# A change to a kernel

A Trainium2 kernel in raw Bass. Each change is traced through the code before it is run; then its result is given, and at the end why.

## The inputs

From the reference program:

~~~python
kernel_name = 'mk_xattn_ffn_d2_seqx_r8_28faa9'
~~~

The reference program's inputs, by name, type and shape:

~~~text
x: float32 [4, 512, 128]
ctx_1024: float32 [4, 77, 128]
mask_BxSxS2_ik0: int32 [4, 512, 77]
L0_xattn_fm_w: float32 [8, 8]
L0_xattn_fm_b: float32 [8]
L0_xattn_fc_w: float32 [128, 256]
L0_xattn_fc_b: float32 [128]
L0_ffn_gate_W: float32 [128, 8]
L0_ffn_W1: float32 [8, 128, 64]
L0_ffn_b1: float32 [8, 64]
L0_ffn_W2: float32 [8, 64, 128]
L0_ffn_b2: float32 [8, 128]
L0_ffn_Ws1: float32 [128, 64]
L0_ffn_bs1: float32 [64]
L0_ffn_Ws2: float32 [64, 128]
L0_ffn_bs2: float32 [128]
L0_ffn_route_scale: float32 []
L1_xattn_Wq: float32 [128, 128]
L1_xattn_bq: float32 [128]
L1_xattn_Wk: float32 [128, 128]
L1_xattn_bk: float32 [128]
L1_xattn_Wv: float32 [128, 128]
L1_xattn_bv: float32 [128]
L1_xattn_Wo: float32 [128, 128]
L1_xattn_bo: float32 [128]
L1_ffn_gate_w: float32 [8, 128]
L1_ffn_gate_up_w: float32 [8, 1024, 128]
L1_ffn_down_w: float32 [8, 128, 512]
~~~

## The kernel

This version passes the check below. Parts that the changes do not touch are left out, as marked.

~~~python
from contextlib import ExitStack
import concourse.bass as bass
from concourse import mybir
F32 = mybir.dt.float32
F32R = mybir.dt.float32r
BF16 = mybir.dt.bfloat16
I32 = mybir.dt.int32
ALU = mybir.AluOpType
ACT = mybir.ActivationFunctionType
AX = mybir.AxisListType
P = 128
NB, SEQ, D = 4, 512, 128
NI = SEQ // P
KEYS = 77
HEADS, HD, FD = 16, 8, 16
HH = HEADS // 2
HK = HH * KEYS
NC = -(-HK // P)
E0, H0 = 8, 64
E1, F1 = 8, 512
EPS = 1e-5
BIG = 3.0e38
SCALE = float(D) ** -0.5
def chunk_rows(c):
    return min(P, HK - c * P)
def chunk_heads(c):
    first = c * P // KEYS
    last = (c * P + chunk_rows(c) - 1) // KEYS
    return first, last + 1
def two_layer_kernel(nc, A, out):
    with ExitStack() as ctx:
        def sem(name):
            return ctx.enter_context(nc.semaphore(name))
        def sb(name, shape, dt=F32, at=ctx):
            return at.enter_context(nc.sbuf_tensor(name, shape, dt))
        ps = ctx.enter_context(nc.psum_tensor("ps", [P, 8, 512], F32))
        bank = [ps[:, i, :] for i in range(8)]
        x = sb("x", [P, NB, NI, D])
        xb = sb("xb", [P, NB, NI, D])
        xn = sb("xn", [P, NB, NI, D])
        xnT = sb("xnT", [P, NB, SEQ])
# ... lines 42 to 44 left out
        ident = sb("ident", [P, P])
# ... lines 46 to 63 left out
        mask_i = sb("mask_i", [P, NB, NI * KEYS], I32)
# ... lines 65 to 68 left out
        iota8 = sb("iota8", [P, NI, E0])
        sel = sb("sel", [3 * HEADS, 2, NC * P], BF16)
        selG = sb("selG", [3 * E0, 4, P], BF16)
        selGt = sb("selGt", [3 * E0, 3, 4 * P], BF16)
        r_s = sb("r_s", [P, 2, NI, E0])
        r_a = sb("r_a", [P, 2, NI, E0])
        r_b = sb("r_b", [P, 2, NI, E0])
        r_o1 = sb("r_o1", [P, 2, NI, E0])
        r_o2 = sb("r_o2", [P, 2, NI, E0])
        r_m = sb("r_m", [P, 2, 6, NI])
        gate = sb("gate", [P, NB, NI, E0])
        l0 = ExitStack()
        ctx_tok = sb("ctx_tok", [KEYS, NB, D], at=l0)
        ctxT = sb("ctxT", [P, NB * KEYS], at=l0)
# ... lines 83 to 85 left out
        KT = sb("KT", [P, NB * KEYS], at=l0)
        VT = sb("VT", [P, NB * KEYS], at=l0)
# ... lines 88 to 103 left out
        nm = sb("nm", [P, 2, NI, 3, HEADS], BF16, at=l0)
        nmr = sb("nmr", [P, 2, NI, HEADS], at=l0)
        nmT = sb("nmT", [3 * HEADS, 2, SEQ], BF16, at=l0)
        early = ExitStack()
        kf = sb("kf", [P, 2, NB * KEYS], at=early)
        kfhi = sb("kfhi", [P, 2, NB * KEYS], F32R, at=early)
        kflo = sb("kflo", [P, 2, NB * KEYS], F32R, at=early)
# ... lines 111 to 115 left out
        on = sb("on", [P, NI, HEADS * FD], at=l0)
        onT = sb("onT", [P, NI, 2, P], at=l0)
        l0.close()
        hraw = sb("hraw", [P, 2, SEQ])
        hg = sb("hg", [P, 2, 4, SEQ])
        hs = sb("hs", [H0, 2, SEQ])
        g3 = sb("g3", [P, NB, NI, 3, E0], BF16)
        g3r = sb("g3r", [P, NB, NI, E0])
        gT3 = sb("gT3", [3 * E0, NB, SEQ], BF16)
        sc = sb("sc", [P, 2, NI, KEYS])
        scm = sb("scm", [P, 2, NI])
        pr = sb("pr", [P, 2, NI, KEYS])
        prT = sb("prT", [KEYS, 2, SEQ])
        srec = sb("srec", [P, 2, NI])
        upn = sb("upn", [P, E1, 8, D])
        dnn = sb("dnn", [P, E1, F1])
        upT = sb("upT", [P, E1, 2 * F1])
        dnT = sb("dnT", [P, E1, 4, D])
        gl = hraw
        hT = hg
        n_ld = [0]
        def load_sem(name):
            return sem("ld_" + name)
        ld_x = [load_sem(f"x{b}") for b in range(NB)]
        ld_ctx, ld_fm, ld_w, ld_small, ld_mask = (load_sem(n) for n in ("ctx", "fm", "w", "small", "mask"))
        ld_up = [load_sem(f"up{e}") for e in range(E1)]
        ld_dn = [load_sem(f"dn{e}") for e in range(E1)]
        stored = sem("stored")
        pool_ident, pool_const, pool_mask, pool_ind, pool_kb = (sem("pool_" + n) for n in ("ident", "const", "mask", "ind", "kb"))
# ... lines 145 to 150 left out
        dve_mv, dve_xn, pe_xT, xT_ready = sem("dve_mv"), sem("dve_xn"), sem("pe_xT"), sem("act_xT")
# ... lines 152 to 155 left out
        dve_x = sem("dve_x")
        pe_lg, act_lg, dve_g, pe_gT, dve_gT, pe_G, pe_h, act_h, dve_hg, pe_y = (
            sem(n) for n in ("pe_lg", "act_lg", "dve_g", "pe_gT", "dve_gT", "pe_G", "pe_h", "act_h", "dve_hg", "pe_y"))
        pe_s1, dve_s1, act_s1, pe_pT, act_pT, pe_o1 = (sem(n) for n in ("pe_s1", "dve_s1", "act_s1", "pe_pT", "act_pT", "pe_o1"))
        pe_upT, act_upT, dve_upT = sem("pe_upT"), sem("act_upT"), sem("dve_upT")
        pe_gu, act_gl, dve_hT, pe_dn, dve_acc = (sem(n) for n in ("pe_gu", "act_gl", "dve_hT", "pe_dn", "dve_acc"))
        x_dram = A["x"].rearrange("b (p i) d -> b p (i d)", i=NI)
        out_dram = out.rearrange("b (p i) d -> b p (i d)", i=NI)
        mask_dram = A["mask_BxSxS2_ik0"].rearrange("b (p i) k -> b p (i k)", i=NI)
        def row(name):
            return A[name].rearrange("(a n) -> a n", a=1)
        def col(name):
            return A[name].rearrange("(n a) -> n a", a=1)
        def everywhere(name, n=P):
            return A[name].partition_broadcast(n)
        block = ctx.enter_context(nc.Block())
        N_SMALL = 14
        N_FM = 2
        N_W = 9
        @block.sync
        def _(sp):
            sp.dma_start(ctx_tok[:, :, :], A["ctx_1024"].rearrange("b k d -> k b d")).then_inc(ld_ctx, 16)
            sp.dma_start(fm[:, 0:HD], A["L0_xattn_fm_w"]).then_inc(ld_fm, 16)
            sp.dma_start(fm[:, HD:HD + 1], col("L0_xattn_fm_b")).then_inc(ld_fm, 16)
            for b in range(NB):
                sp.dma_start(x[:, b, :, :].rearrange("p i d -> p (i d)"), x_dram[b]).then_inc(ld_x[b], 16)
            for n, name in enumerate(("Wq", "Wk", "Wv", "Wo")):
                sp.dma_start(wnat[:, n, :], A["L1_xattn_" + name]).then_inc(ld_w, 16)
            for n, name in enumerate(("bq", "bk", "bv")):
                sp.dma_start(bqkv[:, n:n + 1], col("L1_xattn_" + name)).then_inc(ld_w, 16)
            sp.dma_start(fcn[:, :, :], A["L0_xattn_fc_w"].rearrange("n (a f) -> n a f", a=2)).then_inc(ld_w, 16)
            sp.dma_start(gate1n[:, :], A["L1_ffn_gate_w"]).then_inc(ld_w, 16)
# ... lines 188 to 197 left out
            for t in range(3):
                sp.dma_start(b2[E0 * t:E0 * t + E0, :], A["L0_ffn_b2"]).then_inc(ld_small, 16)
            sp.dma_start(route_scale[:, :], A["L0_ffn_route_scale"].partition_broadcast(P)).then_inc(ld_small, 16)
            for b in range(NB):
                sp.dma_start(mask_i[:, b, :], mask_dram[b]).then_inc(ld_mask, 16)
            sp.wait_ge(pe_fc, NB)
            sp.wait_ge(dve_on, NB * NI)
            sp.wait_ge(act_onT, NB * NI)
            for e in range(E1):
                sp.dma_start(upn[:, e, :, :], A["L1_ffn_gate_up_w"][e].rearrange("(c f) h -> f c h", f=P)).then_inc(ld_up[e], 16)
                sp.dma_start(dnn[:, e, :], A["L1_ffn_down_w"][e]).then_inc(ld_dn[e], 16)
            for b in range(NB):
                sp.wait_ge(dve_acc, NI * ((E1 - 1) * NB + b + 1))
                sp.dma_start(out_dram[b], x[:, b, :, :].rearrange("p i d -> p (i d)")).then_inc(stored, 16)
            sp.wait_ge(stored, 16 * NB)
        def wide(ap, *shape):
            return ap.to_broadcast(list(shape))
        @block.gpsimd
        def _(g):
            link = [0]
            def ordered(ins):
                link[0] += 1
                ins.then_inc(pool_const, 1)
                g.wait_ge(pool_const, link[0])
# ... lines 222 to 226 left out
            def layernorm_rstd(k):
                for b in range(NB):
                    g.wait_ge(dve_mv, k * NB + b + 1)
                    ordered(g.tensor_scalar(rstd[:, b, :], mv[:, b, :, 1], EPS, None, ALU.add))
                    g.tensor_tensor(rstd[:, b, :], rstd[:, b, :], neghalf[:, :], ALU.pow).then_inc(pool_rstd, 1)
# ... lines 232 to 290 left out
            layernorm_rstd(2)
            add_bias(2)
            layernorm_rstd(3)
        @block.vector
        def _(v):
            link = [0]
            def step(ins):
                link[0] += 1
                ins.then_inc(dve_link, 1)
            def settle():
                v.wait_ge(dve_link, link[0])
# ... lines 302 to 311 left out
            def layernorm_apply(k, b):
                v.wait_ge(pool_rstd, k * NB + b + 1)
                for i in range(NI):
                    v.tensor_scalar(xn[:, b, i, :], x[:, b, i, :], mv[:, b, i, 0:1], rstd[:, b, i:i + 1],
                                    ALU.subtract, ALU.mult).then_inc(dve_xn, 1)
            def route(b, scores, sem_done):
                s, a, t = r_s[:, b % 2], r_a[:, b % 2], r_b[:, b % 2]
                o1, o2, m = r_o1[:, b % 2], r_o2[:, b % 2], r_m[:, b % 2]
                def w(i):
                    return wide(m[:, i, :].unsqueeze(2), P, NI, E0)
                def first_best(src, best, onehot, i):
                    step(v.tensor_reduce(m[:, i, :], src, AX.X, ALU.max))
                    settle()
                    step(v.tensor_tensor(t, src, w(i), ALU.is_equal))
                    settle()
                    step(v.tensor_tensor(t, t, iota8[:, :, :], ALU.mult))
                    settle()
                    step(v.tensor_reduce(m[:, i + 1, :], t, AX.X, ALU.max))
                    settle()
                    step(v.tensor_tensor(onehot, t, w(i + 1), ALU.is_equal))
                    settle()
                first_best(s, None, o1, 0)
                step(v.scalar_tensor_tensor(out=a, in0=o1, scalar=-BIG, in1=s, op0=ALU.mult, op1=ALU.add))
                settle()
                first_best(a, None, o2, 2)
                step(v.tensor_tensor(m[:, 4, :], m[:, 0, :], m[:, 2, :], ALU.add))
                settle()
                step(v.reciprocal(m[:, 5, :], m[:, 4, :]))
                settle()
                step(v.tensor_tensor(m[:, 0, :], m[:, 0, :], m[:, 5, :], ALU.mult))
                step(v.tensor_tensor(m[:, 2, :], m[:, 2, :], m[:, 5, :], ALU.mult))
                settle()
                step(v.tensor_tensor(o1, o1, w(0), ALU.mult))
                step(v.tensor_tensor(o2, o2, w(2), ALU.mult))
                settle()
            v.wait_ge(ld_fm, 16 * N_FM)
            v.tensor_copy(fmrep[:, :, :], wide(fm[:, 0:HD].unsqueeze(1), HD, HEADS, HD)).then_inc(dve_c, 1)
            v.wait_ge(pe_ctxT, 1)
            v.tensor_copy(ctxT[:, :], bank[0][:, 0:NB * KEYS]).then_inc(dve_ctxT, 1)
# ... lines 351 to 443 left out
            for b in range(NB):
# ... lines 445 to 450 left out
                step(v.tensor_scalar(s, s, route_scale[:, 0:1], None, ALU.mult))
                settle()
                route(b, s, None)
                o1, o2, r = r_o1[:, b % 2], r_o2[:, b % 2], g3r[:, b]
                step(v.tensor_tensor(r, o1, o2, ALU.add))
                settle()
                step(v.tensor_copy(g3[:, b, :, 0, :], r))
# ... lines 458 to 482 left out
                    layernorm_apply(2, b - 2)
            layernorm_apply(2, NB - 1)
            for b in range(NB):
                v.wait_ge(pe_s1, b + 1)
                if b >= 2:
                    v.wait_ge(act_s1, b - 1)
                s = sc[:, b % 2]
                step(v.tensor_tensor(s, bank[4 + b % 2][:, 0:NI * KEYS].rearrange("p (i k) -> p i k", i=NI),
# ... lines 491 to 515 left out
            for b in range(NB):
# ... lines 517 to 520 left out
                settle()
                v.tensor_tensor(t, lg, wide(m[:, 0, :].unsqueeze(2), P, NI, E1), ALU.subtract).then_inc(dve_g, 1)
                v.wait_ge(act_lg, NB + b + 1)
                route(b, s, None)
                step(v.tensor_tensor(gate[:, b], r_o1[:, b % 2], r_o2[:, b % 2], ALU.add))
                settle()
            for n in range(E1 * NB + 1):
                if n < E1 * NB:
                    for c in range(4):
                        j = 4 * n + c
                        v.wait_ge(act_gl, j + 1)
                        if n >= 2 and c == 0:
                            v.wait_ge(pe_dn, n - 1)
                        v.tensor_tensor(hT[:, n % 2, c, :], gl[:, j % 2, :], bank[2 + j % 2], ALU.mult).then_inc(dve_hT, 1)
                if n >= 1:
                    e, b = divmod(n - 1, NB)
                    v.wait_ge(pe_dn, n)
                    if n > NB:
                        v.wait_ge(dve_acc, (n - NB) * NI)
                    for i in range(NI):
                        v.scalar_tensor_tensor(out=x[:, b, i, :], in0=bank[4 + (n - 1) % 2][:, i * D:(i + 1) * D],
                                               scalar=gate[:, b, i, e:e + 1], in1=x[:, b, i, :],
                                               op0=ALU.mult, op1=ALU.add).then_inc(dve_acc, 1)
        @block.scalar
        def _(s):
            def copy_xT(k, b, src):
                s.wait_ge(pe_xT, k * NB + b + 1)
                s.activation(xnT[:, b, :], src, ACT.Copy).then_inc(xT_ready, 1)
# ... lines 549 to 594 left out
            for b in range(NB):
                for c in range(5):
# ... lines 597 to 603 left out
                    else:
                        if b >= 2:
                            s.wait_ge(pe_y, b - 1)
                        s.activation(hs[:, b % 2, :], bank[1 + n % 2][0:H0, :], ACT.Gelu, bias=bs1[:, 0:1]).then_inc(act_h, 1)
            for b in range(NB):
                copy_xT(2, b, bank[b])
            for b in range(NB):
                s.wait_ge(dve_s1, b + 1)
                if b >= 2:
                    s.wait_ge(pe_pT, b - 1)
                s.activation(pr[:, b % 2], sc[:, b % 2], ACT.Exp, scale=-SCALE).then_inc(act_s1, 1)
            for b in range(NB):
                s.wait_ge(pe_pT, b + 1)
                if b >= 2:
                    s.wait_ge(pe_o1, 2 * (b - 1))
# ... lines 619 to 621 left out
            for b in range(NB):
                s.wait_ge(dve_g, NB + b + 1)
                s.activation(r_s[:, b % 2], r_a[:, b % 2], ACT.Exp).then_inc(act_lg, 1)
            for e in range(E1):
                for c in range(3):
                    n = 3 * e + c
                    s.wait_ge(pe_upT, n + 1)
                    dst = upT[:, e, c * 512:(c + 1) * 512] if c < 2 else dnT[:, e, :, :].rearrange("p c d -> p (c d)")
                    s.activation(dst, bank[n % 2], ACT.Copy).then_inc(act_upT, 1)
            for n in range(E1 * NB * 4):
                s.wait_ge(pe_gu, n + 1)
                if n >= 2:
                    s.wait_ge(dve_hT, n - 1)
                s.activation(gl[:, n % 2, :], bank[n % 2], ACT.Gelu).then_inc(act_gl, 1)
        @block.tensor
        def _(pe):
            def mm(out_, lhsT, rhs, start=True, stop=True):
                return pe.matmul(out_, lhsT, rhs, start=start, stop=stop, skip_group_check=True)
            def transpose_xn(k, b, dst):
                for i in range(NI):
                    pe.wait_ge(dve_xn, (k * NB + b) * NI + i + 1)
                    ins = pe.transpose(dst[:, i * P:(i + 1) * P], xn[:, b, i, :], ident[:, :])
                ins.then_inc(pe_xT, 1)
# ... lines 645 to 795 left out
            for b in range(NB + 1):
# ... lines 797 to 819 left out
                if b >= 1:
# ... lines 821 to 833 left out
                    ins.then_inc(pe_y, 1)
            pe.wait_ge(dve_x, 2 * NB)
            for b in range(NB):
                transpose_xn(2, b, bank[b])
            for b in range(NB):
                pe.wait_ge(xT_ready, 2 * NB + b + 1)
                if b >= 2:
                    pe.wait_ge(dve_s1, b - 1)
                for i in range(NI):
                    o = bank[4 + b % 2][:, i * KEYS:(i + 1) * KEYS]
                    mm(o, xnT[:, b, i * P:(i + 1) * P], keyA[:, b * KEYS:(b + 1) * KEYS], True, False)
                    ins = mm(o, ones_row[:, :], keyc[:, b * KEYS:(b + 1) * KEYS], False, True)
                ins.then_inc(pe_s1, 1)
            for b in range(NB + 1):
                if b < NB:
                    pe.wait_ge(act_s1, b + 1)
                    if b >= 2:
                        pe.wait_ge(act_pT, b - 1)
                    for i in range(NI):
                        ins = pe.transpose(bank[b % 2][0:KEYS, i * P:(i + 1) * P], pr[:, b % 2, i, :], ident[:, :])
                    ins.then_inc(pe_pT, 1)
                if b >= 1:
                    p = b - 1
# ... lines 857 to 871 left out
                for i in range(NI):
                    ins = mm(bank[4 + b][:, i * E1:(i + 1) * E1], xnT[:, b, i * P:(i + 1) * P], gate1[:, :])
                ins.then_inc(pe_lg, 1)
            for e in range(E1):
                pe.wait_ge(ld_up[e], 16)
                pe.wait_ge(ld_dn[e], 16)
                for c in range(3):
                    n = 3 * e + c
                    if n >= 2:
                        pe.wait_ge(act_upT, n - 1)
                    for j in range(4):
                        src = upn[:, e, 4 * c + j, :] if c < 2 else dnn[:, e, j * P:(j + 1) * P]
                        ins = pe.transpose(bank[n % 2][:, j * P:(j + 1) * P], src, ident[:, :])
                    ins.then_inc(pe_upT, 1)
            pe.wait_ge(act_upT, 3 * E1)
            for n in range(E1 * NB + 1):
                if n < E1 * NB:
                    e, b = divmod(n, NB)
                    for c in range(4):
                        j = 4 * n + c
                        if j >= 2:
                            pe.wait_ge(dve_hT, j - 1)
                        mm(bank[j % 2], upT[:, e, c * P:(c + 1) * P], xnT[:, b, :])
                        mm(bank[2 + j % 2], upT[:, e, F1 + c * P:F1 + (c + 1) * P], xnT[:, b, :]).then_inc(pe_gu, 1)
                if n >= 1:
                    e, b = divmod(n - 1, NB)
                    pe.wait_ge(dve_hT, 4 * n)
                    if n >= 3:
                        pe.wait_ge(dve_acc, (n - 2) * NI)
                    elif n == 1:
                        pe.wait_ge(act_lg, 2 * NB)
                    for i in range(NI):
                        for c in range(4):
                            ins = mm(bank[4 + (n - 1) % 2][:, i * D:(i + 1) * D],
                                     hT[:, (n - 1) % 2, c, i * P:(i + 1) * P], dnT[:, e, c, :], c == 0, c == 3)
                    ins.then_inc(pe_dn, 1)
_INS = ["x", "ctx_1024", "mask_BxSxS2_ik0", "L0_xattn_fm_w", "L0_xattn_fm_b", "L0_xattn_fc_w", "L0_xattn_fc_b",
        "L0_ffn_gate_W", "L0_ffn_W1", "L0_ffn_b1", "L0_ffn_W2", "L0_ffn_b2", "L0_ffn_Ws1", "L0_ffn_bs1", "L0_ffn_Ws2",
        "L0_ffn_bs2", "L0_ffn_route_scale", "L1_xattn_Wq", "L1_xattn_bq", "L1_xattn_Wk", "L1_xattn_bk", "L1_xattn_Wv",
        "L1_xattn_bv", "L1_xattn_Wo", "L1_xattn_bo", "L1_ffn_gate_w", "L1_ffn_gate_up_w", "L1_ffn_down_w"]
def kernel(**inputs):
# ... lines 913 to 918 left out
    for name in _INS:
# ... lines 920 to 923 left out
        aps[name] = nc.dram_tensor(f"in_{name}_dram", a.shape, _mybir.dt.from_np(a.dtype), kind="ExternalInput").ap()
    out = nc.dram_tensor("out_0_dram", (NB, SEQ, D), F32, kind="ExternalOutput").ap()
# ... lines 926 to 929 left out
~~~

## The check

Each version is built for the chip and then run in the instruction-level simulator with its race detector on. The run must end, and the outputs must be finite and agree with the reference within bounds. A version can fail by a data race, a semaphore race, a deadlock, NaN or inf, wrong values, a read of memory that it has not written, or a refusal by the build. The simulator fills memory that was never written with NaN and refuses most reads of bytes that still belong to an earlier tile.

## Change 1, to the kernel above

~~~diff
--- before.py
+++ after.py
@@ -18,6 +18,11 @@
 NC = -(-HK // P)
 E0, H0 = 8, 64
 E1, F1 = 8, 512
+WR = 3
+NT = NB * NI
+CH = 2
+ROWS = NT * P
+NBLK = CH * NT + E1 - 1
 EPS = 1e-5
 BIG = 3.0e38
 SCALE = float(D) ** -0.5
@@ -76,7 +81,6 @@
         r_o1 = sb("r_o1", [P, 2, NI, E0])
         r_o2 = sb("r_o2", [P, 2, NI, E0])
         r_m = sb("r_m", [P, 2, 6, NI])
-        gate = sb("gate", [P, NB, NI, E0])
         l0 = ExitStack()
         ctx_tok = sb("ctx_tok", [KEYS, NB, D], at=l0)
         ctxT = sb("ctxT", [P, NB * KEYS], at=l0)
@@ -116,23 +120,72 @@
         on = sb("on", [P, NI, HEADS * FD], at=l0)
         onT = sb("onT", [P, NI, 2, P], at=l0)
         l0.close()
-        hraw = sb("hraw", [P, 2, SEQ])
-        hg = sb("hg", [P, 2, 4, SEQ])
-        hs = sb("hs", [H0, 2, SEQ])
-        g3 = sb("g3", [P, NB, NI, 3, E0], BF16)
-        g3r = sb("g3r", [P, NB, NI, E0])
-        gT3 = sb("gT3", [3 * E0, NB, SEQ], BF16)
         sc = sb("sc", [P, 2, NI, KEYS])
         scm = sb("scm", [P, 2, NI])
         pr = sb("pr", [P, 2, NI, KEYS])
         prT = sb("prT", [KEYS, 2, SEQ])
         srec = sb("srec", [P, 2, NI])
-        upn = sb("upn", [P, E1, 8, D])
-        dnn = sb("dnn", [P, E1, F1])
-        upT = sb("upT", [P, E1, 2 * F1])
-        dnT = sb("dnT", [P, E1, 4, D])
-        gl = hraw
-        hT = hg
+        upn = sb("upn", [P, WR, 8, D])
+        dnn = sb("dnn", [P, WR, F1])
+        uphi = sb("uphi", [P, E1 * 2 * F1], F32R)
+        uplo = sb("uplo", [P, E1 * 2 * F1], F32R)
+        dnT = sb("dnT", [P, E1 * F1])
+        onehot = sb("onehot", [P, CH, NT, E1])
+        wgt = sb("wgt", [P, CH, NT])
+        cnt = sb("cnt", [P, NT + 1, E1], BF16)
+        lower = sb("lower", [P, P], BF16)
+        onesb = sb("onesb", [P, P], BF16)
+        before = sb("before", [P, E1, E1])
+        iota_n = sb("iota_n", [P, E1, NT])
+        iota_k = sb("iota_k", [P, NBLK])
+        iota_r = sb("iota_r", [P, P], BF16)
+        tile_q = sb("tile_q", [P, CH * NT], BF16)
+        p_one = sb("p_one", [P, 1])
+        pad_row = sb("pad_row", [P, 1])
+        m_n = sb("m_n", [P, E1])
+        m_cmp = sb("m_cmp", [P, E1, NT])
+        m_nb = sb("m_nb", [P, E1])
+        m_bb = sb("m_bb", [P, E1])
+        m_ce = sb("m_ce", [P, E1])
+        m_lt = sb("m_lt", [P, E1, E1])
+        m_at = sb("m_at", [P, NT, E1])
+        m_pos = sb("m_pos", [P, CH * NT])
+        m_posi = sb("m_posi", [P, 3, CH * NT], I32)
+        m_posf = sb("m_posf", [P, 2, CH * NT])
+        m_pe = sb("m_pe", [P, CH, NT, E1])
+        m_k = sb("m_k", [1, NBLK, E1])
+        m_kf = sb("m_kf", [1, NBLK])
+        blk_e = sb("blk_e", [1, NBLK], I32)
+        inv = sb("inv", [P, 2, NBLK])
+        row_f = sb("row_f", [P, 3, NBLK])
+        src_row = sb("src_row", [P, NBLK], I32)
+        dst_row = sb("dst_row", [P, NBLK], I32)
+        gidx = sb("gidx", [P, 2], I32)
+        sidx = sb("sidx", [P, 2], I32)
+        carrier = sb("carrier", [P, 1], I32)
+        mlp = ExitStack()
+        hraw = sb("hraw", [P, 2, SEQ], at=mlp)
+        hg = sb("hg", [P, 2, 4, SEQ], at=mlp)
+        hs = sb("hs", [H0, 2, SEQ], at=mlp)
+        g3 = sb("g3", [P, NB, NI, 3, E0], BF16, at=mlp)
+        g3r = sb("g3r", [P, NB, NI, E0], at=mlp)
+        gT3 = sb("gT3", [3 * E0, NB, SEQ], BF16, at=mlp)
+        mlp.close()
+        slots = ExitStack()
+        r_hot = sb("r_hot", [P, CH * NT, P], BF16, at=slots)
+        b_hot = sb("b_hot", [P, CH * NT, NBLK], BF16, at=slots)
+        b_val = sb("b_val", [P, CH * NT, 2, NBLK], BF16, at=slots)
+        slots.close()
+        yc = sb("yc", [P, 2, CH, NI, D])
+        gl = sb("gl", [P, 2, F1])
+        hh = sb("hh", [P, 2, F1])
+        hhT = sb("hhT", [P, 2, 4, P])
+        xg = sb("xg", [P, 2, D])
+        xghi = sb("xghi", [P, 2, P], F32R)
+        xglo = sb("xglo", [P, 2, P], F32R)
+        yb = sb("yb", [P, 2, D])
+        xn_dram = nc.dram_tensor("xn_dram", (ROWS, D), F32, kind="Internal").ap()
+        y_dram = nc.dram_tensor("y_dram", (CH * ROWS + P, D), F32, kind="Internal").ap()
         n_ld = [0]
         def load_sem(name):
             return sem("ld_" + name)
@@ -158,10 +211,18 @@
             sem(n) for n in ("pe_lg", "act_lg", "dve_g", "pe_gT", "dve_gT", "pe_G", "pe_h", "act_h", "dve_hg", "pe_y"))
         pe_s1, dve_s1, act_s1, pe_pT, act_pT, pe_o1 = (sem(n) for n in ("pe_s1", "dve_s1", "act_s1", "pe_pT", "act_pT", "pe_o1"))
         pe_upT, act_upT, dve_upT = sem("pe_upT"), sem("act_upT"), sem("dve_upT")
-        pe_gu, act_gl, dve_hT, pe_dn, dve_acc = (sem(n) for n in ("pe_gu", "act_gl", "dve_hT", "pe_dn", "dve_acc"))
-        x_dram = A["x"].rearrange("b (p i) d -> b p (i d)", i=NI)
-        out_dram = out.rearrange("b (p i) d -> b p (i d)", i=NI)
-        mask_dram = A["mask_BxSxS2_ik0"].rearrange("b (p i) k -> b p (i k)", i=NI)
+        dve_cnt, pe_rank, dve_hot, pe_inv, dve_idx = (sem(n) for n in ("dve_cnt", "pe_rank", "dve_hot", "pe_inv", "dve_idx"))
+        pe_xg, dve_xg, pe_up, act_gl, dve_h, pe_hT, act_hT, pe_y1, dve_y1 = (
+            sem(n) for n in ("pe_xg", "dve_xg", "pe_up", "act_gl", "dve_h", "pe_hT", "act_hT", "pe_y1", "dve_y1"))
+        xn_stored = sem("xn_stored")
+        gathered = [sem("gathered0"), sem("gathered1")]
+        scattered = [sem("scattered0"), sem("scattered1")]
+        y_loaded = [sem(f"y_loaded{b}") for b in range(NB)]
+        dve_out = sem("dve_out")
+        pool_gidx, pool_sidx = sem("pool_gidx"), sem("pool_sidx")
+        x_dram = A["x"].rearrange("b (i p) d -> b p i d", p=P)
+        out_dram = out.rearrange("b (i p) d -> b p i d", p=P)
+        mask_dram = A["mask_BxSxS2_ik0"].rearrange("b (i p) k -> b p i k", p=P)
         def row(name):
             return A[name].rearrange("(a n) -> a n", a=1)
         def col(name):
@@ -178,7 +239,7 @@
             sp.dma_start(fm[:, 0:HD], A["L0_xattn_fm_w"]).then_inc(ld_fm, 16)
             sp.dma_start(fm[:, HD:HD + 1], col("L0_xattn_fm_b")).then_inc(ld_fm, 16)
             for b in range(NB):
-                sp.dma_start(x[:, b, :, :].rearrange("p i d -> p (i d)"), x_dram[b]).then_inc(ld_x[b], 16)
+                sp.dma_start(x[:, b, :, :], x_dram[b]).then_inc(ld_x[b], 16)
             for n, name in enumerate(("Wq", "Wk", "Wv", "Wo")):
                 sp.dma_start(wnat[:, n, :], A["L1_xattn_" + name]).then_inc(ld_w, 16)
             for n, name in enumerate(("bq", "bk", "bv")):
@@ -199,16 +260,30 @@
                 sp.dma_start(b2[E0 * t:E0 * t + E0, :], A["L0_ffn_b2"]).then_inc(ld_small, 16)
             sp.dma_start(route_scale[:, :], A["L0_ffn_route_scale"].partition_broadcast(P)).then_inc(ld_small, 16)
             for b in range(NB):
-                sp.dma_start(mask_i[:, b, :], mask_dram[b]).then_inc(ld_mask, 16)
+                sp.dma_start(mask_i[:, b, :].rearrange("p (i k) -> p i k", i=NI), mask_dram[b]).then_inc(ld_mask, 16)
             sp.wait_ge(pe_fc, NB)
             sp.wait_ge(dve_on, NB * NI)
             sp.wait_ge(act_onT, NB * NI)
             for e in range(E1):
-                sp.dma_start(upn[:, e, :, :], A["L1_ffn_gate_up_w"][e].rearrange("(c f) h -> f c h", f=P)).then_inc(ld_up[e], 16)
-                sp.dma_start(dnn[:, e, :], A["L1_ffn_down_w"][e]).then_inc(ld_dn[e], 16)
-            for b in range(NB):
-                sp.wait_ge(dve_acc, NI * ((E1 - 1) * NB + b + 1))
-                sp.dma_start(out_dram[b], x[:, b, :, :].rearrange("p i d -> p (i d)")).then_inc(stored, 16)
+                if e >= WR:
+                    sp.wait_ge(pe_upT, 3 * (e - WR + 1))
+                sp.dma_start(upn[:, e % WR, :, :], A["L1_ffn_gate_up_w"][e].rearrange("(c f) h -> f c h", f=P)).then_inc(ld_up[e], 16)
+                sp.dma_start(dnn[:, e % WR, :], A["L1_ffn_down_w"][e]).then_inc(ld_dn[e], 16)
+            for b in range(NB):
+                sp.wait_ge(dve_xn, (3 * NB + b + 1) * NI)
+                sp.dma_start(xn_dram[b * SEQ:(b + 1) * SEQ, :].rearrange("(i p) d -> p i d", p=P), xn[:, b, :, :]).then_inc(xn_stored, 16)
+            for s in range(2):
+                sp.wait_ge(scattered[s], 16 * ((NBLK - s + 1) // 2))
+            for b in range(NB):
+                if b >= 2:
+                    sp.wait_ge(dve_out, b - 1)
+                for c in range(CH):
+                    sp.dma_start(yc[:, b % 2, c, :, :],
+                                 y_dram[c * ROWS + b * SEQ:c * ROWS + (b + 1) * SEQ, :].rearrange("(i p) d -> p i d", p=P))\
+                        .then_inc(y_loaded[b], 16)
+            for b in range(NB):
+                sp.wait_ge(dve_out, b + 1)
+                sp.dma_start(out_dram[b], x[:, b, :, :]).then_inc(stored, 16)
             sp.wait_ge(stored, 16 * NB)
         def wide(ap, *shape):
             return ap.to_broadcast(list(shape))
@@ -291,6 +366,55 @@
             layernorm_rstd(2)
             add_bias(2)
             layernorm_rstd(3)
+            def const(t, value=None, **iota):
+                if value is not None:
+                    ordered(g.memset(t, value))
+                else:
+                    ordered(g.iota(t, allow_small_or_imprecise_dtypes=True, **iota))
+            const(lower[:, :], 1.0)
+            ordered(g.affine_select(out=lower[:, :], in_=lower[:, :], compare_op=ALU.is_gt, fill=0.0, base=0,
+                                    pattern=[[1, P]], channel_multiplier=-1))
+            const(onesb[:, :], 1.0)
+            const(cnt[:, NT, :], 0.0)
+            const(before[:, :, :], 1.0)
+            ordered(g.affine_select(out=before[:, :, :], in_=before[:, :, :], compare_op=ALU.is_gt, fill=0.0, base=0,
+                                    pattern=[[1, E1], [-1, E1]], channel_multiplier=0))
+            const(iota_n[:, :, :], pattern=[[0, E1], [P, NT]], base=0, channel_multiplier=0)
+            const(iota_k[:, :], pattern=[[1, NBLK]], base=0, channel_multiplier=0)
+            const(iota_r[:, :], pattern=[[1, P]], base=0, channel_multiplier=0)
+            const(tile_q[:, :], pattern=[[1, CH * NT]], base=0, channel_multiplier=0)
+            const(p_one[:, :], pattern=[[0, 1]], base=1, channel_multiplier=1)
+            const(pad_row[:, :], pattern=[[0, 1]], base=CH * ROWS + 1, channel_multiplier=1)
+            g.memset(gidx[:, :], 0).then_inc(pool_mask, 1)
+            def gather(k, s):
+                g.tensor_copy(gidx[:, s:s + 1], src_row[:, bass.ds(k, 1)]).then_inc(pool_gidx, 1)
+                g.wait_ge(pool_gidx, k + 1)
+                g.memset(carrier[:, :], 0)
+                g.indirect_dma_start(xg[:, s, :], None, xn_dram, bass.IndirectOffsetOnAxis(ap=gidx[:, s:s + 1], axis=0))\
+                    .then_inc(gathered[s], 16)
+            def scatter(k, s):
+                g.wait_ge(dve_y1, k + 1)
+                g.tensor_copy(sidx[:, s:s + 1], dst_row[:, bass.ds(k, 1)]).then_inc(pool_sidx, 1)
+                g.wait_ge(pool_sidx, k + 1)
+                g.memset(carrier[:, :], 0)
+                g.indirect_dma_start(y_dram, bass.IndirectOffsetOnAxis(ap=sidx[:, s:s + 1], axis=0), yb[:, s, :], None)\
+                    .then_inc(scattered[s], 16)
+            g.wait_ge(dve_idx, 1)
+            g.wait_ge(xn_stored, 16 * NB)
+            for k in range(2):
+                gather(k, k)
+            for k in range(2):
+                g.wait_ge(pe_xg, k + 1)
+                gather(k + 2, k)
+            with g.Fori(2, NBLK - 3, 2) as k0:
+                for s in range(2):
+                    g.wait_ge(pe_xg, k0 + s + 1)
+                    gather(k0 + s + 2, s)
+                    scatter(k0 + s - 2, s)
+            g.wait_ge(pe_xg, NBLK - 2)
+            gather(NBLK - 1, (NBLK - 1) % 2)
+            for k in range(NBLK - 5, NBLK):
+                scatter(k, k % 2)
         @block.vector
         def _(v):
             link = [0]
@@ -340,9 +464,6 @@
                 settle()
                 step(v.tensor_tensor(m[:, 0, :], m[:, 0, :], m[:, 5, :], ALU.mult))
                 step(v.tensor_tensor(m[:, 2, :], m[:, 2, :], m[:, 5, :], ALU.mult))
-                settle()
-                step(v.tensor_tensor(o1, o1, w(0), ALU.mult))
-                step(v.tensor_tensor(o2, o2, w(2), ALU.mult))
                 settle()
             v.wait_ge(ld_fm, 16 * N_FM)
             v.tensor_copy(fmrep[:, :, :], wide(fm[:, 0:HD].unsqueeze(1), HD, HEADS, HD)).then_inc(dve_c, 1)
@@ -451,7 +572,10 @@
                 step(v.tensor_scalar(s, s, route_scale[:, 0:1], None, ALU.mult))
                 settle()
                 route(b, s, None)
-                o1, o2, r = r_o1[:, b % 2], r_o2[:, b % 2], g3r[:, b]
+                o1, o2, r, m = r_o1[:, b % 2], r_o2[:, b % 2], g3r[:, b], r_m[:, b % 2]
+                step(v.tensor_tensor(o1, o1, wide(m[:, 0, :].unsqueeze(2), P, NI, E0), ALU.mult))
+                step(v.tensor_tensor(o2, o2, wide(m[:, 2, :].unsqueeze(2), P, NI, E0), ALU.mult))
+                settle()
                 step(v.tensor_tensor(r, o1, o2, ALU.add))
                 settle()
                 step(v.tensor_copy(g3[:, b, :, 0, :], r))
@@ -483,6 +607,12 @@
                     layernorm_apply(2, b - 2)
             layernorm_apply(2, NB - 1)
             for b in range(NB):
+                for e in (2 * b, 2 * b + 1):
+                    for c in range(2):
+                        n = 2 * e + c
+                        cols = slice(n * SEQ, (n + 1) * SEQ)
+                        v.wait_ge(act_upT, 3 * e + c + 1)
+                        v.tensor_tensor(uplo[:, cols], bank[2 + c], uphi[:, cols].bitcast(F32), ALU.subtract).then_inc(dve_upT, 1)
                 v.wait_ge(pe_s1, b + 1)
                 if b >= 2:
                     v.wait_ge(act_s1, b - 1)
@@ -522,25 +652,109 @@
                 v.tensor_tensor(t, lg, wide(m[:, 0, :].unsqueeze(2), P, NI, E1), ALU.subtract).then_inc(dve_g, 1)
                 v.wait_ge(act_lg, NB + b + 1)
                 route(b, s, None)
-                step(v.tensor_tensor(gate[:, b], r_o1[:, b % 2], r_o2[:, b % 2], ALU.add))
-                settle()
-            for n in range(E1 * NB + 1):
-                if n < E1 * NB:
-                    for c in range(4):
-                        j = 4 * n + c
-                        v.wait_ge(act_gl, j + 1)
-                        if n >= 2 and c == 0:
-                            v.wait_ge(pe_dn, n - 1)
-                        v.tensor_tensor(hT[:, n % 2, c, :], gl[:, j % 2, :], bank[2 + j % 2], ALU.mult).then_inc(dve_hT, 1)
-                if n >= 1:
-                    e, b = divmod(n - 1, NB)
-                    v.wait_ge(pe_dn, n)
-                    if n > NB:
-                        v.wait_ge(dve_acc, (n - NB) * NI)
+                o1, o2, tiles = r_o1[:, b % 2], r_o2[:, b % 2], slice(b * NI, (b + 1) * NI)
+                step(v.tensor_copy(onehot[:, 0, tiles, :], o1))
+                step(v.tensor_copy(onehot[:, 1, tiles, :], o2))
+                step(v.tensor_copy(wgt[:, 0, tiles], m[:, 0, :]))
+                step(v.tensor_copy(wgt[:, 1, tiles], m[:, 2, :]))
+                v.tensor_tensor(cnt[:, tiles, :], o1, o2, ALU.add).then_inc(dve_cnt, 1)
+            rank = bank[6][:, 0:(NT + 1) * E1].rearrange("p (t e) -> p t e", e=E1)
+            v.wait_ge(pool_mask, 4)
+            v.wait_ge(pe_rank, 1)
+            step(v.tensor_copy(m_n[:, :], rank[:, NT, :]))
+            settle()
+            step(v.tensor_tensor(m_cmp[:, :, :], wide(m_n[:, :].unsqueeze(2), P, E1, NT), iota_n[:, :, :], ALU.is_gt))
+            settle()
+            step(v.tensor_reduce(m_nb[:, :], m_cmp[:, :, :], AX.X, ALU.add))
+            settle()
+            step(v.tensor_tensor(m_lt[:, :, :], wide(m_nb[:, :].unsqueeze(1), P, E1, E1), before[:, :, :], ALU.mult))
+            settle()
+            step(v.tensor_reduce(m_bb[:, :], m_lt[:, :, :], AX.X, ALU.add))
+            settle()
+            step(v.tensor_tensor(m_ce[:, :], m_bb[:, :], m_nb[:, :], ALU.add))
+            step(v.scalar_tensor_tensor(out=m_at[:, :, :], in0=wide(m_bb[:, :].unsqueeze(1), P, NT, E1), scalar=float(P),
+                                        in1=rank[:, 0:NT, :], op0=ALU.mult, op1=ALU.add))
+            settle()
+            step(v.tensor_tensor(m_pe[:, :, :, :], onehot[:, :, :, :], wide(m_at[:, :, :].unsqueeze(1), P, CH, NT, E1), ALU.mult))
+            settle()
+            step(v.tensor_reduce(m_pos[:, :].rearrange("p (c t) -> p c t", c=CH), m_pe[:, :, :, :], AX.X, ALU.add))
+            settle()
+            step(v.tensor_copy(m_posi[:, 0, :], m_pos[:, :]))
+            settle()
+            step(v.tensor_scalar(m_posi[:, 1, :], m_posi[:, 0, :], P - 1, None, ALU.bitwise_and))
+            step(v.tensor_scalar(m_posi[:, 2, :], m_posi[:, 0, :], 7, None, ALU.logical_shift_right))
+            settle()
+            step(v.tensor_copy(m_posf[:, :, :], m_posi[:, 1:3, :]))
+            settle()
+            step(v.tensor_tensor(b_hot[:, :, :], wide(m_posf[:, 1, :].unsqueeze(2), P, CH * NT, NBLK),
+                                 wide(iota_k[:, :].unsqueeze(1), P, CH * NT, NBLK), ALU.is_equal))
+            for n in range(CH * NT):
+                step(v.tensor_scalar(r_hot[:, n, :], iota_r[:, :], m_posf[:, 0, n:n + 1], None, ALU.is_equal))
+            settle()
+            step(v.tensor_tensor(b_val[:, :, 0, :], b_hot[:, :, :], wide(tile_q[:, :].unsqueeze(2), P, CH * NT, NBLK), ALU.mult))
+            step(v.tensor_scalar(b_val[:, :, 1, :], b_hot[:, :, :], p_one[:, 0:1], None, ALU.mult))
+            settle()
+            step(v.tensor_tensor(m_k[:, :, :], wide(m_ce[0:1, :].unsqueeze(1), 1, NBLK, E1),
+                                 wide(iota_k[0:1, :].unsqueeze(2), 1, NBLK, E1), ALU.is_le))
+            settle()
+            step(v.tensor_reduce(m_kf[:, :], m_k[:, :, :], AX.X, ALU.add))
+            settle()
+            v.tensor_scalar(blk_e[:, :], m_kf[:, :], float(E1 - 1), None, ALU.min).then_inc(dve_hot, 1)
+            v.wait_ge(pe_inv, 1)
+            step(v.tensor_copy(inv[:, :, :], bank[7][:, 0:2 * NBLK].rearrange("p (a k) -> p a k", a=2)))
+            settle()
+            q, u, row, t0, t1 = inv[:, 0, :], inv[:, 1, :], row_f[:, 0, :], row_f[:, 1, :], row_f[:, 2, :]
+            step(v.scalar_tensor_tensor(out=row, in0=q, scalar=float(P), in1=u, op0=ALU.mult, op1=ALU.add))
+            step(v.tensor_scalar(t0, q, float(NT), -float(ROWS), ALU.is_ge, ALU.mult))
+            step(v.tensor_scalar(t1, u, 0.0, pad_row[:, 0:1], ALU.is_equal, ALU.mult))
+            settle()
+            step(v.scalar_tensor_tensor(out=t0, in0=row, scalar=-1.0, in1=t0, op0=ALU.add, op1=ALU.add))
+            step(v.scalar_tensor_tensor(out=t1, in0=row, scalar=-1.0, in1=t1, op0=ALU.add, op1=ALU.add))
+            settle()
+            step(v.tensor_scalar(src_row[:, :], t0, 0.0, None, ALU.max))
+            settle()
+            v.tensor_copy(dst_row[:, :], t1).then_inc(dve_idx, 1)
+            def split_xg(k, s):
+                v.wait_ge(pe_xg, k + 1)
+                v.tensor_copy(xghi[:, s, :], bank[7][:, 0:P]).then_inc(dve_xg, 1)
+                v.wait_ge(dve_xg, 2 * k + 1)
+                v.tensor_tensor(xglo[:, s, :], bank[7][:, 0:P], xghi[:, s, :].bitcast(F32), ALU.subtract).then_inc(dve_xg, 1)
+            def gate_up(k, s, first=False):
+                v.wait_ge(act_gl, k + 1)
+                if not first:
+                    v.wait_ge(pe_hT, k - 1)
+                v.tensor_tensor(hh[:, s, :], gl[:, s, :], bank[2 + s], ALU.mult).then_inc(dve_h, 1)
+            def copy_y(k, s, first=False):
+                v.wait_ge(pe_y1, k + 1)
+                if not first:
+                    v.wait_ge(scattered[s], 8 * k - 8 * s)
+                v.tensor_copy(yb[:, s, :], bank[6][:, 0:D]).then_inc(dve_y1, 1)
+            split_xg(0, 0)
+            for k in range(4):
+                gate_up(k, k % 2, first=k < 2)
+                if k >= 2:
+                    copy_y(k - 2, k % 2, first=True)
+                split_xg(k + 1, (k + 1) % 2)
+            with v.Fori(4, NBLK - 1, 2) as k0:
+                for s in range(2):
+                    gate_up(k0 + s, s)
+                    copy_y(k0 + s - 2, s)
+                    split_xg(k0 + s + 1, 1 - s)
+            gate_up(NBLK - 1, 0)
+            for k in range(NBLK - 3, NBLK):
+                copy_y(k, k % 2)
+            for b in range(NB):
+                v.wait_ge(y_loaded[b], 32)
+                for c in range(CH):
                     for i in range(NI):
-                        v.scalar_tensor_tensor(out=x[:, b, i, :], in0=bank[4 + (n - 1) % 2][:, i * D:(i + 1) * D],
-                                               scalar=gate[:, b, i, e:e + 1], in1=x[:, b, i, :],
-                                               op0=ALU.mult, op1=ALU.add).then_inc(dve_acc, 1)
+                        at = yc[:, b % 2, c, i, :]
+                        ins = v.scalar_tensor_tensor(out=x[:, b, i, :], in0=at, scalar=wgt[:, c, b * NI + i:b * NI + i + 1],
+                                                     in1=x[:, b, i, :], op0=ALU.mult, op1=ALU.add)
+                        if c < CH - 1 or i < NI - 1:
+                            step(ins)
+                    if c < CH - 1:
+                        settle()
+                ins.then_inc(dve_out, 1)
         @block.scalar
         def _(s):
             def copy_xT(k, b, src):
@@ -607,7 +821,15 @@
                         s.activation(hs[:, b % 2, :], bank[1 + n % 2][0:H0, :], ACT.Gelu, bias=bs1[:, 0:1]).then_inc(act_h, 1)
             for b in range(NB):
                 copy_xT(2, b, bank[b])
-            for b in range(NB):
+            def copy_weights(e):
+                for c in range(3):
+                    s.wait_ge(pe_upT, 3 * e + c + 1)
+                    cols = slice((2 * e + c) * SEQ, (2 * e + c + 1) * SEQ)
+                    dst = uphi[:, cols] if c < 2 else dnT[:, e * F1:(e + 1) * F1]
+                    s.activation(dst, bank[2 + c] if c < 2 else bank[0], ACT.Copy).then_inc(act_upT, 1)
+            for b in range(NB):
+                copy_weights(2 * b)
+                copy_weights(2 * b + 1)
                 s.wait_ge(dve_s1, b + 1)
                 if b >= 2:
                     s.wait_ge(pe_pT, b - 1)
@@ -622,17 +844,27 @@
             for b in range(NB):
                 s.wait_ge(dve_g, NB + b + 1)
                 s.activation(r_s[:, b % 2], r_a[:, b % 2], ACT.Exp).then_inc(act_lg, 1)
-            for e in range(E1):
-                for c in range(3):
-                    n = 3 * e + c
-                    s.wait_ge(pe_upT, n + 1)
-                    dst = upT[:, e, c * 512:(c + 1) * 512] if c < 2 else dnT[:, e, :, :].rearrange("p c d -> p (c d)")
-                    s.activation(dst, bank[n % 2], ACT.Copy).then_inc(act_upT, 1)
-            for n in range(E1 * NB * 4):
-                s.wait_ge(pe_gu, n + 1)
-                if n >= 2:
-                    s.wait_ge(dve_hT, n - 1)
-                s.activation(gl[:, n % 2, :], bank[n % 2], ACT.Gelu).then_inc(act_gl, 1)
+            def gelu(k, s_, first=False):
+                s.wait_ge(pe_up, k + 1)
+                if not first:
+                    s.wait_ge(dve_h, k - 1)
+                s.activation(gl[:, s_, :], bank[s_], ACT.Gelu).then_inc(act_gl, 1)
+            def copy_hT(k, s_, first=False):
+                s.wait_ge(pe_hT, k + 1)
+                if not first:
+                    s.wait_ge(pe_y1, k - 1)
+                s.activation(hhT[:, s_, :, :].rearrange("p c t -> p (c t)"), bank[4], ACT.Copy).then_inc(act_hT, 1)
+            for k in range(4):
+                gelu(k, k % 2, first=k < 2)
+                if k >= 1:
+                    copy_hT(k - 1, (k - 1) % 2, first=k <= 2)
+            with s.Fori(4, NBLK - 1, 2) as k0:
+                for s_ in range(2):
+                    gelu(k0 + s_, s_)
+                    copy_hT(k0 + s_ - 1, 1 - s_)
+            gelu(NBLK - 1, 0)
+            copy_hT(NBLK - 2, 1)
+            copy_hT(NBLK - 1, 0)
         @block.tensor
         def _(pe):
             def mm(out_, lhsT, rhs, start=True, stop=True):
@@ -835,7 +1067,25 @@
             pe.wait_ge(dve_x, 2 * NB)
             for b in range(NB):
                 transpose_xn(2, b, bank[b])
-            for b in range(NB):
+            def turn_weights(e):
+                pe.wait_ge(ld_up[e], 16)
+                pe.wait_ge(ld_dn[e], 16)
+                for c in range(3):
+                    if c == 2:
+                        pe.wait_ge(xT_ready, 2 * NB + NB)
+                        if e >= 1:
+                            pe.wait_ge(act_upT, 3 * e)
+                    elif e >= 1:
+                        pe.wait_ge(dve_upT, 2 * (e - 1) + c + 1)
+                    else:
+                        pe.wait_ge(xT_ready, 2 * NB + NB)
+                    for j in range(4):
+                        src = upn[:, e % WR, 4 * c + j, :] if c < 2 else dnn[:, e % WR, j * P:(j + 1) * P]
+                        ins = pe.transpose((bank[2 + c] if c < 2 else bank[0])[:, j * P:(j + 1) * P], src, ident[:, :])
+                    ins.then_inc(pe_upT, 1)
+            for b in range(NB):
+                turn_weights(2 * b)
+                turn_weights(2 * b + 1)
                 pe.wait_ge(xT_ready, 2 * NB + b + 1)
                 if b >= 2:
                     pe.wait_ge(dve_s1, b - 1)
@@ -844,6 +1094,7 @@
                     mm(o, xnT[:, b, i * P:(i + 1) * P], keyA[:, b * KEYS:(b + 1) * KEYS], True, False)
                     ins = mm(o, ones_row[:, :], keyc[:, b * KEYS:(b + 1) * KEYS], False, True)
                 ins.then_inc(pe_s1, 1)
+            pe.wait_ge(act_upT, 3 * E1)
             for b in range(NB + 1):
                 if b < NB:
                     pe.wait_ge(act_s1, b + 1)
@@ -872,39 +1123,74 @@
                 for i in range(NI):
                     ins = mm(bank[4 + b][:, i * E1:(i + 1) * E1], xnT[:, b, i * P:(i + 1) * P], gate1[:, :])
                 ins.then_inc(pe_lg, 1)
-            for e in range(E1):
-                pe.wait_ge(ld_up[e], 16)
-                pe.wait_ge(ld_dn[e], 16)
-                for c in range(3):
-                    n = 3 * e + c
-                    if n >= 2:
-                        pe.wait_ge(act_upT, n - 1)
-                    for j in range(4):
-                        src = upn[:, e, 4 * c + j, :] if c < 2 else dnn[:, e, j * P:(j + 1) * P]
-                        ins = pe.transpose(bank[n % 2][:, j * P:(j + 1) * P], src, ident[:, :])
-                    ins.then_inc(pe_upT, 1)
-            pe.wait_ge(act_upT, 3 * E1)
-            for n in range(E1 * NB + 1):
-                if n < E1 * NB:
-                    e, b = divmod(n, NB)
-                    for c in range(4):
-                        j = 4 * n + c
-                        if j >= 2:
-                            pe.wait_ge(dve_hT, j - 1)
-                        mm(bank[j % 2], upT[:, e, c * P:(c + 1) * P], xnT[:, b, :])
-                        mm(bank[2 + j % 2], upT[:, e, F1 + c * P:F1 + (c + 1) * P], xnT[:, b, :]).then_inc(pe_gu, 1)
-                if n >= 1:
-                    e, b = divmod(n - 1, NB)
-                    pe.wait_ge(dve_hT, 4 * n)
-                    if n >= 3:
-                        pe.wait_ge(dve_acc, (n - 2) * NI)
-                    elif n == 1:
-                        pe.wait_ge(act_lg, 2 * NB)
-                    for i in range(NI):
-                        for c in range(4):
-                            ins = mm(bank[4 + (n - 1) % 2][:, i * D:(i + 1) * D],
-                                     hT[:, (n - 1) % 2, c, i * P:(i + 1) * P], dnT[:, e, c, :], c == 0, c == 3)
-                    ins.then_inc(pe_dn, 1)
+            pe.wait_ge(dve_x, 3 * NB)
+            pe.wait_ge(pool_mask, 4)
+            pe.wait_ge(dve_cnt, NB)
+            rank = bank[6][:, 0:(NT + 1) * E1]
+            mm(rank, lower[:, :], cnt[:, :, :].rearrange("p t e -> p (t e)"), True, False)
+            for t in range(NT):
+                left = NT - t
+                ins = mm(rank[:, (t + 1) * E1:].rearrange("p (t e) -> p t e", e=E1), onesb[:, :],
+                         wide(cnt[:, t:t + 1, :], P, left, E1), False, t == NT - 1)
+            ins.then_inc(pe_rank, 1)
+            pe.wait_ge(dve_hot, 1)
+            pe.wait_ge(act_lg, 2 * NB)
+            for n in range(CH * NT):
+                ins = mm(bank[7][:, 0:2 * NBLK], r_hot[:, n, :], b_val[:, n, :, :].rearrange("p a k -> p (a k)"),
+                         n == 0, n == CH * NT - 1)
+            ins.then_inc(pe_inv, 1)
+            def turn_xg(k, s, first=False):
+                pe.wait_ge(gathered[s], 8 * k - 8 * s + 16)
+                if not first:
+                    pe.wait_ge(dve_xg, 2 * k)
+                pe.transpose(bank[7][:, 0:P], xg[:, s, :], ident[:, :]).then_inc(pe_xg, 1)
+            def up(k, s, first=False):
+                e = pe.value_load(blk_e[0:1, bass.ds(k, 1)], min_val=0, max_val=E1 - 1)
+                pe.wait_ge(dve_xg, 2 * k + 2)
+                if not first:
+                    pe.wait_ge(dve_h, k - 1)
+                for a in range(2):
+                    o = bank[2 * a + s]
+                    mm(o, xghi[:, s, :], uphi[:, bass.ds(e * (2 * F1) + a * F1, F1)], True, False)
+                    mm(o, xghi[:, s, :], uplo[:, bass.ds(e * (2 * F1) + a * F1, F1)], False, False)
+                    ins = mm(o, xglo[:, s, :], uphi[:, bass.ds(e * (2 * F1) + a * F1, F1)], False, True)
+                ins.then_inc(pe_up, 1)
+            def turn_h(k, s, first=False):
+                pe.wait_ge(dve_h, k + 1)
+                if not first:
+                    pe.wait_ge(act_hT, k)
+                for c in range(4):
+                    ins = pe.transpose(bank[4][:, c * P:(c + 1) * P], hh[:, s, c * P:(c + 1) * P], ident[:, :])
+                ins.then_inc(pe_hT, 1)
+            def down(k, s, first=False):
+                e = pe.value_load(blk_e[0:1, bass.ds(k, 1)], min_val=0, max_val=E1 - 1)
+                pe.wait_ge(act_hT, k + 1)
+                if not first:
+                    pe.wait_ge(dve_y1, k)
+                for c in range(4):
+                    ins = mm(bank[6][:, 0:D], hhT[:, s, c, :], dnT[:, bass.ds(e * F1 + c * P, P)], c == 0, c == 3)
+                ins.then_inc(pe_y1, 1)
+            pe.wait_ge(dve_upT, 2 * E1)
+            turn_xg(0, 0, first=True)
+            for k in range(4):
+                up(k, k % 2, first=k < 2)
+                if k >= 2:
+                    down(k - 2, k % 2, first=k == 2)
+                if k >= 1:
+                    turn_h(k - 1, (k - 1) % 2, first=k == 1)
+                turn_xg(k + 1, (k + 1) % 2)
+            with pe.Fori(4, NBLK - 1, 2) as k0:
+                for s in range(2):
+                    up(k0 + s, s)
+                    down(k0 + s - 2, s)
+                    turn_h(k0 + s - 1, 1 - s)
+                    turn_xg(k0 + s + 1, 1 - s)
+            up(NBLK - 1, 0)
+            down(NBLK - 3, 0)
+            turn_h(NBLK - 2, 1)
+            down(NBLK - 2, 1)
+            turn_h(NBLK - 1, 0)
+            down(NBLK - 1, 0)
 _INS = ["x", "ctx_1024", "mask_BxSxS2_ik0", "L0_xattn_fm_w", "L0_xattn_fm_b", "L0_xattn_fc_w", "L0_xattn_fc_b",
         "L0_ffn_gate_W", "L0_ffn_W1", "L0_ffn_b1", "L0_ffn_W2", "L0_ffn_b2", "L0_ffn_Ws1", "L0_ffn_bs1", "L0_ffn_Ws2",
         "L0_ffn_bs2", "L0_ffn_route_scale", "L1_xattn_Wq", "L1_xattn_bq", "L1_xattn_Wk", "L1_xattn_bk", "L1_xattn_Wv",
~~~

### Trace

Step 1. The diff in order.
- Constants: WR=3, NT=16, CH=2, ROWS=2048, NBLK=39.
- Buffers: `gate` and `upT` go. `upn`/`dnn` shrink to 3 slots; `uphi`, `uplo`, flat `dnT`, the sorting buffers and the `mlp`/`slots` overlays come in, with two DRAM scratch tensors.
- Semaphores: `pe_gu`, `dve_hT`, `pe_dn`, `dve_acc` go; dispatch semaphores arrive. Token layout changes to `(i p)`.
- SP: weight ring on `pe_upT`, store of `xn`, loads of `yc`, output on `dve_out`.
- GpSimd: constants, gather, scatter, `Fori`.
- Vector: the scale of o1/o2 moves out of `route`; `uplo` subtraction inside the layer-1 score loop; ranking, block pipeline, combine.
- Scalar: `copy_weights` inside the Exp loop; block pipeline.
- Tensor: `turn_weights` inside the score loop; a new `act_upT` wait after it; rank, inverse and block pipeline.

Step 2. Space. Old weights took 32+16+32+16 = 96 KiB per partition. New: `upn` 12, `dnn` 6, `uphi` 32, `uplo` 32, `dnT` 16 = 98 KiB. The last overlay (yc 16, gl 4, hh 4, hhT 4, xg, xghi, xglo, yb 1 each) is 32 KiB against about 29 KiB of the old MLP buffers. Small sorting buffers add some 8 to 10 KiB. Growth is roughly 13 KiB; the base total cannot be formed, because many allocations are left out. No refusal can be claimed from this.

Step 3. Layout. Rows now sit at `(i p)`, and x, mask, `xn_dram` and out all use it: row `b*SEQ + i*P + p`. Tile index `b*NI+i` times 128 plus p gives the same row, so `q*P + u - 1` with u = p+1 recovers it. Consistent.

Step 4. Block count. 4096 assignments fill 32 blocks, plus at most 7 for rounding: 39 = NBLK. Values in `b_val` are at most 31 and 128, exact in BF16. The reduction `before` keeps e' < e when e - e' > 0. This holds.

Step 5. Weight ring. SP for e=3 waits `pe_upT` >= 3, which is the last transpose of expert 0, reader of slot 0. For e=7 it waits 15, expert 4 done. The slot reuse is ordered, provided PE progresses.

Step 6. Is the bank use of the weight turn safe? c=0,1 write banks 2 and 3, c=2 writes bank 0; scores use banks 4 and 5. For e=0 PE waits `xT_ready` >= 12, so ACT has copied banks 0 to 3. For e>=1, c<2 waits `dve_upT` >= 2(e-1)+c+1, after both the ACT copy and the DVE subtraction. c=2 waits `act_upT` >= 3e, all of expert e-1 copied. ACT and DVE reads of one bank are chained by `v.wait_ge(act_upT, 3 * e + c + 1)`. No collision is seen.

Step 7. The queues of this phase, by hand. Does interleaving the weights leave the older waits satisfiable? ACT per b: `copy_weights(2b)`, `copy_weights(2b+1)`, `s.wait_ge(dve_s1, b + 1)`, then for b>=2 `s.wait_ge(pe_pT, b - 1)`, then Exp with `act_s1`.
DVE per b: four subtractions, `pe_s1` >= b+1, for b>=2 `act_s1` >= b-1, then the score work.
PE per b: `turn_weights(2b)`, `turn_weights(2b+1)`, for b>=2 `dve_s1` >= b-1, score matmuls, `pe_s1`. Only after the whole loop comes `pe.wait_ge(act_upT, 3 * E1)`, then the loop that transposes `pr` and increments `pe_pT`.

Step 8. First trips. b=0: PE turns experts 0 and 1; ACT brings `act_upT` to 6, DVE `dve_upT` to 4; PE posts `pe_s1` 1; DVE posts `dve_s1`; ACT posts `act_s1` 1. b=1: experts 2 and 3, `act_upT` 12, `dve_upT` 8, `act_s1` 2. No `pe_pT` wait yet.

Step 9. b=2: experts 4 and 5 bring `act_upT` to 18 and `dve_upT` to 12. PE passes `dve_s1` >= 1, posts `pe_s1` 3. DVE passes `act_s1` >= 1, posts `dve_s1` 3. ACT passes `dve_s1` >= 3 and reaches `s.wait_ge(pe_pT, 1)`.
Who posts `pe_pT`? Only `ins.then_inc(pe_pT, 1)` in the later loop is printed. Its consumers `s.wait_ge(pe_pT, b + 1)` count from zero for this phase, paired with one increment per b, so no earlier increment is built into the count.

Step 10. Meanwhile PE enters b=3. `turn_weights(6)`: c=0 needs `dve_upT` >= 11, c=1 needs 12, c=2 needs `act_upT` >= 18; all hold, so `pe_upT` reaches 21. `turn_weights(7)`, c=0: needs `dve_upT` >= 13. The 13th increment is DVE's subtraction for e=6, c=0, which waits `act_upT` >= 19. The 19th `act_upT` is the first copy of `copy_weights(6)`, which ACT issues only at b=3, behind its b=2 wait on `pe_pT` >= 1. PE's first `pe_pT` lies behind `turn_weights(7)`.
The circle is closed: PE waits on DVE, DVE on ACT, ACT on PE.

Step 11. Could any reordering release it? The semaphore waits are in each engine's own stream, and the Trainium skill's tensor-engine page allows only a weight load to be pulled ahead of matmuls in flight; transposes are matmuls and stay in order. Even if `turn_weights(7)` passed, `pe.wait_ge(act_upT, 3 * E1)` asks for 24 before any `pe_pT`, while ACT stands at 18. Two independent closures of the same cycle.
In the earlier kernel PE's score loop had only `dve_s1` waits, so `pe_pT` 1 could follow. The moved weight work is what makes the old double-buffer wait unsatisfiable.

Step 12. Remaining places. The dispatch pipeline comes after the stall. `scattered[s]` at k=4 waits 32 for s=0, meaning two scatters of that parity (k=0, 2): sound. For k=5, s=1: 40-8 = 32, also two. PE `gathered[s]` at k=2: 16+16 = 32, second gather of slot 0. GpSimd loops k0=2..35: gathers 4..37, scatters 0..33; then gather 38 and scatters 34..38: complete. DVE loop k0=4..37 with step 2 ends at 37, copy_y to 35; the tail does 36..38. Counts close.

Step 13. Weighing. The space sum is open and could give a refusal, but no printed line shows one. The wait cycle of steps 9 to 11 does not depend on timing or data. The forecast is that the run stops with ACT waiting on `pe_pT` >= 1, PE on `dve_upT` >= 13 and DVE on `act_upT` >= 19.

Verdict before the run: it deadlocks (chance of passing: 2 in 100).

### Result

The version deadlocked.

~~~text
DeadlockException: Deadlock detected!
simulate(): machine quiescent with 44 timeline(s) still parked — deadlock:
  core 0 I-111: parked on SemWait { wait: SyncWait { sync_type: semaphore, id: 155, ant_name: Some("dve_xn"), wait_mode: sem_ge_imm, wait_value: Some(52), wait_reg: None }, receive_overhead_ns: 0 }
  core 0 I-1248: parked on SemWait { wait: SyncWait { sync_type: semaphore, id: 191, ant_name: Some("act_upT"), wait_mode: sem_ge_imm, wait_value: Some(19), wait_reg: None }, receive_overhead_ns: 7 }
  core 0 I-2047: parked on SemWait { wait: SyncWait { sync_type: semaphore, id: 187, ant_name: Some("pe_pT"), wait_mode: sem_ge_imm, wait_value: Some(1), wait_reg: None }, receive_overhead_ns: 8 }
[cut]
~~~

## Trying a fix

Steps 9 to 11 found it: ACT parks on `pe_pT` at 1 and DVE on `act_upT` at 19, the first copy of `copy_weights(6)`. The 52 on `dve_xn` is SP's, a follower; the message is cut before any PE line. Copies must run one trip ahead of ACT's `pe_pT` wait.

~~~diff
--- before.py
+++ after.py
@@ -828,8 +828,11 @@
                     dst = uphi[:, cols] if c < 2 else dnT[:, e * F1:(e + 1) * F1]
                     s.activation(dst, bank[2 + c] if c < 2 else bank[0], ACT.Copy).then_inc(act_upT, 1)
-            for b in range(NB):
-                copy_weights(2 * b)
-                copy_weights(2 * b + 1)
+            copy_weights(0)
+            copy_weights(1)
+            for b in range(NB):
                 s.wait_ge(dve_s1, b + 1)
+                if b + 1 < NB:
+                    copy_weights(2 * b + 2)
+                    copy_weights(2 * b + 3)
                 if b >= 2:
                     s.wait_ge(pe_pT, b - 1)
~~~

At b=2 ACT now copies experts 6 and 7 before its `pe_pT` wait, so `act_upT` reaches 24, DVE finishes its subtractions and PE reaches the `pr` transposes. `act_s1` 1 now follows the copies of experts 2 and 3, which need no `act_s1`. Copy order, counts and space stay. The dispatch pipeline has never run; its padding blocks scatter to shared rows of `y_dram`, which may show a race. A pass is likelier than not. Chance of passing: 76 in 100.

The patched version failed with a data race.

~~~text
RaceCondition: Single-core race (core 0)
WRITE(y_dram) without proper synchronization with prior op WRITE(y_dram) that updates scattered0 to 240, but this WRITE only waited on scattered0 >= 224. Both are SDMA packets (numbered per (queue, engine) ring, over the whole run, in the order their producers registered them): prior is packet #61 on SWDGE queue 0 (qPoolDynamic) engine 12; current is packet #63 on SWDGE queue 0 (qPoolDynamic) engine 12: same ring (engine 12), but no packet from #61 up to (not including) #63 carries DMB or WB, and a bit on the later packet itself orders nothing before it. Remedy: DMB or WB on the earlier packet [cut]
[cut]
~~~

### A second try, on top of the first

The first fault is gone: the run reached the dispatch pipeline, where a fault the deadlock hid shows. `scattered0` reaches 240 at its 15th scatter, block 28. The current write is block 29's: its `dve_y1` proves `copy_y(28)`'s wait, `scattered[0]` at 8*28 = 224, and `copy_y(29)`'s on `scattered[1]`. Packets #61 and #63 fit, with a gather between. Change 1's `pad_row` depends on the partition only, so empty slots of any two blocks write the same row of `y_dram`, and nothing makes `scatter(29)` wait for block 28; one ring orders no write after a write. Every adjacent pair lacks this order. Each scatter must await its predecessor: 8*k + 8*s on `scattered[1 - s]`. Rows per block would also do, but need a new index table. The message is cut.

~~~diff
--- before.py
+++ after.py
@@ -395,4 +395,5 @@
             def scatter(k, s):
                 g.wait_ge(dve_y1, k + 1)
+                g.wait_ge(scattered[1 - s], 8 * k + 8 * s)
                 g.tensor_copy(sidx[:, s:s + 1], dst_row[:, bass.ds(k, 1)]).then_inc(pool_sidx, 1)
                 g.wait_ge(pool_sidx, k + 1)
~~~

For k=29, s=1 the wait is `scattered[0]` at 240, the full count of block 28; for k=28 it is `scattered[1]` at 224, fourteen odd scatters. For k=0 it is zero and passes. Only earlier scatters, already issued by GpSimd, are awaited, so no cycle arises, and later increments follow the wait. Space is unchanged. What remains is a further fault in the last blocks or the combine, or wrong values, neither of which has run. Chance of passing: 84 in 100.

The patched version passed the check.

The run confirms that both faults are gone and that the last blocks and the combine are correct; the patched version was not run on a chip. The patch adds more order than needed: `yc` loads no padding row of `y_dram`, and the new wait also holds scatters whose rows are disjoint. It gives up the overlap of neighbouring scatters. The first try's "must run one trip ahead" is too strong: moving only the copies of experts 6 and 7 before the b=2 `pe_pT` wait would also do. In the second try, only empty slots on the same partition share a padding row. Rows per block would need no new table of block numbers: `iota_k` already holds them, and the padding row could be computed from it, with `y_dram` made larger.

## Why change 1 failed

An engine passes its waits in stream order, so an increment issued behind a wait in the same stream cannot help to satisfy it; the code alone decides this. In the passing kernel the weight turning came after the attention, so `pe_pT` did not depend on it. The Trainium skill's page on debugging hangs lists unsatisfiable semaphore waits as a cause of hangs, so a chip would hang too (not run).

The second rule is that nothing orders the writes of two DMAs into the same bytes unless the kernel does, and the race detector asks for that order even where nobody reads the bytes. The Trainium skill's page on DMA bandwidth and descriptors gives the completion semaphore as the ordering to use, since a shared queue or engine does not order writes. The waits of `copy_y` protect the slots of `yb`, which alternate by parity. Through `dve_y1` they order a scatter after all earlier ones except its immediate predecessor, as the message's 224 against 240 shows; the padding rows are shared by all blocks. Before the change nothing was scattered: each store to `out_dram` had its own rows, so no two DMAs met there. Since the padding rows are not read, their order decides no output value.

The trace in hindsight. Steps 9 and 10 decided it. PE's wait on `dve_upT` >= 13 was recounted but is cut from the message.

Step 11 is false in "had only `dve_s1` waits": that loop also had `pe.wait_ge(xT_ready, 2 * NB + b + 1)`; the point about `pe_pT` stands. Step 2 is false in "yc 16" and in the 32 KiB built on it: `yc` is [P, 2, CH, NI, D] in F32, 2*2*4*128*4 bytes = 8 KiB per partition, so that overlay is 24 KiB, below the roughly 29 KiB of the MLP buffers, and the growth is about 3 KiB less than the step says. Step 12 is false in "k0=2..35" and "k0=4..37 with step 2 ends at 37": `k0` ends at 34 and 36, and `k0 + s` reaches 35 and 37. Its gather, scatter and copy ranges are right.

Step 12 checked the scatters of one parity against each other and closed the counts, but did not compare the destination rows of neighbouring blocks, so it missed the second fault. Step 4 had already allowed for rounding, which is where the padding slots come from.

Step 9's claim that `pe_pT` starts at zero rested partly on left-out lines; the parked wait for 1 agrees with it. The version reached simulation, so the space doubt of step 2 produced no refusal. The first run did not reach the dispatch pipeline; the first try's run did, and the patched version completed it.

To carry over. When work is moved earlier into loops of several engines, list each old slot-reuse wait in those loops and check that its increment does not lie behind moved work that needs something issued after that very wait, running the trips up to the first where the reuse wait applies and one beyond. When double-buffered scatters share a destination, check neighbouring trips for common rows too, padding rows included.
